# A change to a kernel

A Trainium2 kernel in raw Bass. Each change is traced through the code before it is run; then its result is given, and at the end why.

## The inputs

From the reference program:

~~~python
kernel_name = 'mk_vit_tower_d1_tok_img256_03ee64'
~~~

The reference program's inputs, by name, type and shape:

~~~text
x: float32 [4, 256, 56, 56]
L0_tok_w1: float32 [768, 256]
L0_tok_b1: float32 [768]
L0_tok_w2: float32 [256, 256]
L0_tok_b2: float32 [256]
L0_tok_pos_emb: float32 [7, 7]
L0_attn_qkv_w: float32 [256, 768]
L0_attn_qkv_b: float32 [768]
L0_attn_proj_w: float32 [256, 256]
L0_attn_proj_b: float32 [256]
L0_attn_rpb_table: float32 [127, 8]
L0_ffn_attention_mask: float32 [8, 1, 1, 4096]
L0_ffn_wr: float32 [256, 1]
L0_ffn_br: float32 [1]
L0_ffn_w1: float32 [256, 1024]
L0_ffn_b1: float32 [1024]
L0_ffn_w2: float32 [1024, 256]
L0_ffn_b2: float32 [256]
~~~

## The kernel

This version passes the check below. Parts that the changes do not touch are left out, as marked.

~~~python
from contextlib import ExitStack
import concourse.bass as bass
from concourse import mybir
ALU = mybir.AluOpType
ACT = mybir.ActivationFunctionType
AX = mybir.AxisListType
F32 = mybir.dt.float32
F32R = mybir.dt.float32r
B = 4
C = 256
CT = C // 128
SIDE = 56
N = SIDE * SIDE
NH = 8
DH = C // NH
WS = 4
GROUP = SIDE // 2 * WS
UNIT = 2 * GROUP
UNITS = B * N // UNIT
HALFROW = SIDE // 2
CH = 448
CHUNKS = B * N // CH
PER_IMAGE = N // CH
QT = 112
NQ = CH // QT
G = 2
HG = NH // G
FIRST = 64
KT = 1 + (N - FIRST) // 128
SLOTS = 5
STACK = 3 * DH
# ... lines 32 to 36 left out
EPS = 1e-5
def view(dram, offset, dims):
    return bass.AP(dram.tensor, offset, dims)
def setup_tables(nc, d):
    with ExitStack() as ctx:
        sb = lambda n, s, t=F32: ctx.enter_context(nc.sbuf_tensor(n, s, t))
        sem = lambda n: ctx.enter_context(nc.semaphore(n))
# ... lines 44 to 46 left out
        corner = sb("corner", [128, NH, 128])
# ... lines 48 to 59 left out
        def _(sp):
# ... lines 61 to 65 left out
            for v in range(4):
                for r in range(WS):
                    for p in range(WS):
                        src = view(d.pos_emb, (WS - 1 - r) * 7 + WS - 1 - p, [[0, 7], [7, WS], [1, WS]])
                        dst = table(v, (r * HALFROW + p) * GROUP,
# ... lines 71 to 83 left out
            for v in (2, 3):
                for r in range(WS):
                    for a, b in ((26, 24), (24, 26)):
                        dst = table(v, (r * HALFROW + a) * GROUP + b, [[GROUP, 2], [HALFROW, WS], [1, 2]])
# ... lines 88 to 123 left out
def window_attention(nc, d):
    with ExitStack() as ctx:
        sb = lambda n, s, t=F32: ctx.enter_context(nc.sbuf_tensor(n, s, t))
        ps = lambda n, s: ctx.enter_context(nc.psum_tensor(n, s, F32))
        sem = lambda n: ctx.enter_context(nc.semaphore(n))
# ... lines 129 to 132 left out
        ones = sb("ones", [GROUP, DH])
# ... lines 134 to 139 left out
        prob = [sb(f"prob{i}", [GROUP, NH, GROUP]) for i in range(2)]
# ... lines 141 to 147 left out
        consts_in, id_zero, id_set, ones_set, odd_in = (
            sem("consts_in"), sem("id_zero"), sem("id_set"), sem("ones_set"), sem("odd_in"))
# ... lines 150 to 160 left out
        def _(sp):
# ... lines 162 to 170 left out
            def pair(m, last_row):
# ... lines 172 to 175 left out
            def store(m, u):
                sp.wait_ge(o_kept, 4 * m + 2 * u + 2)
                sp.dma_start(d.a1[2 * m + u], oT[u][:, :, :]).then_inc(o_out[u], 16)
# ... lines 179 to 214 left out
        def _(pe):
# ... lines 216 to 218 left out
            def project(n, u):
                pe.wait_ge(x_in[u], 8 * (n - u) + 16)
                for job in range(2 * CT):
# ... lines 222 to 225 left out
                    for c in range(CT):
                        mm = nc.tensor.matmul(ps_q[:, job % 2, 0:UNIT], w[:, c, job * 128:(job + 1) * 128],
                                              xT[u][:, c, :], start=(c == 0), stop=(c == CT - 1))
                    mm.then_inc(qkv_ready, 1)
                for half in range(2):
                    pe.wait_ge(qk_kept, 2 * CT * n + 2 * CT - 1 + half)
                    for c in range(CT):
                        x = xT[u][:, c, half * GROUP:(half + 1) * GROUP]
                        mm = nc.tensor.matmul(ps_q[0:GROUP, half, 0:C], x, w[:, c, 2 * C:3 * C],
                                              start=(c == 0), stop=(c == CT - 1))
                    mm.then_inc(qkv_ready, 1)
            def scores(n, u, half):
                k = 2 * n + half
                pe.wait_ge(logit_ready, k)
                pe.wait_ge(qk_kept, 2 * CT * (n + 1))
                for c in range(CT):
                    for j in range(4):
                        rows = slice(32 * j, 32 * j + 32)
                        q = qk[u][rows, c, half * GROUP:(half + 1) * GROUP]
                        kk = qk[u][rows, CT + c, half * GROUP:(half + 1) * GROUP]
                        mm = nc.tensor.matmul(ps_s[:, j, c * GROUP:(c + 1) * GROUP], q, kk, start=True, stop=True)
                mm.then_inc(s_ready, 1)
            def weighted(n, u, half):
# ... lines 249 to 251 left out
                for h in range(NH):
                    mm = nc.tensor.transpose(ps_t[0:GROUP, h // 4, (h % 4) * GROUP:(h % 4 + 1) * GROUP],
# ... lines 254 to 262 left out
                for c in range(CT):
                    for j in range(4):
                        mm = nc.tensor.matmul(ps_t[32 * j:32 * j + 32, 0, (CT + c) * GROUP:(CT + c + 1) * GROUP],
                                              ones[:, :], probT[half][:, 2 * j + c, :], start=True, stop=True)
                mm.then_inc(o_ready, 1)
            def unit(n, u, more):
                scores(n, u, 1)
# ... lines 270 to 272 left out
                if more:
                    scores(n + 1, 1 - u, 0)
                weighted(n, u, 1)
            project(0, 0)
            scores(0, 0, 0)
            with pe.Fori(0, UNITS // 2 - 1) as m:
# ... lines 279 to 283 left out
        def _(dve):
            dve.wait_ge(consts_in, 16 * (3 + 2 * CT))
            def logits(n, u, half):
# ... lines 287 to 292 left out
                nc.vector.scalar_tensor_tensor(
                    out=logit[half][:, :, :].rearrange("p (j c) k -> p j (c k)", j=4),
                    in0=ps_s[:, :, 0:2 * GROUP], scalar=SCALE,
                    in1=table, op0=ALU.mult, op1=ALU.add).then_inc(logit_ready, 1)
                dve.wait_ge(logit_ready, k + 1)
                nc.vector.tensor_reduce(top[half][:, :], logit[half][:, :, :], AX.X, ALU.max).then_inc(top_ready, 1)
            def keep_v(n, u):
                for half in range(2):
                    dve.wait_ge(qkv_ready, JOBS * n + 2 * CT + 1 + half)
                    nc.vector.tensor_tensor(v[u][:, half, :], ps_q[0:GROUP, half, 0:C], bias_v[:, :],
                                            ALU.add).then_inc(v_kept, 1)
            def outputs(n, u, half):
# ... lines 305 to 311 left out
                dst = oT[u][:, :, :].rearrange("p c (r h k) -> p c h r k", r=WS, h=2)[:, :, half]
                for c in range(CT):
                    ins = nc.vector.tensor_tensor(
                        dst[:, c], ps_t[:, 0, c * GROUP:(c + 1) * GROUP].rearrange("p (r k) -> p r k", r=WS),
                        rden[:, c, :].rearrange("p (r k) -> p r k", r=WS), ALU.mult)
# ... lines 317 to 327 left out
            with dve.Fori(0, UNITS // 2 - 1) as m:
# ... lines 329 to 333 left out
        def _(act):
            act.wait_ge(consts_in, 16 * (3 + 2 * CT))
# ... lines 336 to 341 left out
            def exps(n, half):
                k = 2 * n + half
                act.wait_ge(shifted, k + 1)
                nc.scalar.activation(prob[half][:, :, :], logit[half][:, :, :], ACT.Exp).then_inc(prob_ready, 1)
# ... lines 346 to 360 left out
            with act.Fori(0, UNITS // 2 - 1) as m:
# ... lines 362 to 365 left out
def project_qkv(nc, d):
    with ExitStack() as ctx:
        sb = lambda n, s, t=F32: ctx.enter_context(nc.sbuf_tensor(n, s, t))
        ps = lambda n, s: ctx.enter_context(nc.psum_tensor(n, s, F32))
        sem = lambda n: ctx.enter_context(nc.semaphore(n))
        w_out = sb("w_out", [128, CT, C])
        w = sb("w_qkv2", [128, CT, 3 * C])
        bias_out = sb("bias_out", [QT, NQ, C])
        bias_v = sb("bias_v2", [QT, NQ, C])
        bias_col = sb("bias_col2", [128, 2 * CT])
        ident = sb("ident2", [128, 128])
        minus_half = sb("minus_half", [QT, NQ])
# ... lines 378 to 384 stand in the diff
        xnT = sb("xnT", [128, CT, CH])
        full = [sb(f"full{i}", [128, CH]) for i in range(2)]
        hi = [sb(f"hi{i}", [128, CH], F32R) for i in range(2)]
        lo = [sb(f"lo{i}", [128, CH], F32R) for i in range(2)]
        v = sb("v_rows", [QT, NQ, C])
        ps_h = ps("ps_h", [128, 2, 512])
# ... lines 391 to 393 left out
        consts_in, id_zero, id_set, half_set = sem("consts_in2"), sem("id_zero2"), sem("id_set2"), sem("half_set")
        a_in = [sem(f"a_in{i}") for i in range(2)]
        h_ready, h_kept, h_out = sem("h_ready"), sem("h_kept"), sem("h_out")
        stats_ready, mv_ready, veps_ready, rstd_ready, xn_ready = (
            sem("stats_ready"), sem("mv_ready"), sem("veps_ready"), sem("rstd_ready"), sem("xn_ready"))
        xT_ready, xT_kept, q_ready, full_ready, hi_ready, lo_ready, parts_out = (
            sem("xT_ready"), sem("xT_kept"), sem("q_ready"), sem("full_ready"), sem("hi_ready"), sem("lo_ready"),
# ... lines 401 to 407 stand in the diff
        def _(sp):
            sp.dma_start(w_out[:, :, :], d.w_tok_out.rearrange("(t p) n -> p t n", p=128)).then_inc(consts_in, 16)
            sp.dma_start(w[:, :, :], d.w_qkv.rearrange("(t p) n -> p t n", p=128)).then_inc(consts_in, 16)
            sp.dma_start(bias_col[:, :], d.b_qkv[0:2 * C].rearrange("(t p) -> p t", p=128),
                         allow_slow_non_contiguous=True).then_inc(consts_in, 16)
            sp.dma_start(bias_out[:, :, :], view(d.b_tok_out, 0, [[0, QT], [0, NQ], [1, C]])).then_inc(consts_in, 16)
            sp.dma_start(bias_v[:, :, :], view(d.b_qkv, 2 * C, [[0, QT], [0, NQ], [1, C]])).then_inc(consts_in, 16)
# ... lines 415 to 417 left out
            def stores(m):
                sp.wait_ge(h_kept, 2 * m + 2)
                sp.dma_start(d.h1[m], h1[:, :, :]).then_inc(h_out, 16)
# ... lines 421 to 429 left out
            with sp.Fori(0, CHUNKS // 2 - 1) as m2:
# ... lines 431 to 442 left out
        def _(pool):
            nc.gpsimd.memset(ident[:, :], 0.0).then_inc(id_zero, 1)
            pool.wait_ge(id_zero, 1)
            nc.gpsimd.affine_select(out=ident[:, :], in_=ident[:, :], compare_op=ALU.not_equal, fill=1.0, base=0,
                                    pattern=[[-1, 128]], channel_multiplier=1).then_inc(id_set, 1)
            nc.gpsimd.memset(minus_half[:, :], -0.5).then_inc(half_set, 1)
            pool.wait_ge(half_set, 1)
            def root(m):
                pool.wait_ge(veps_ready, m + 1)
                nc.gpsimd.tensor_tensor(rstd[:, :], veps[:, :], minus_half[:, :], ALU.pow).then_inc(rstd_ready, 1)
            def low(m, job):
                pool.wait_ge(hi_ready, QK * m + job + 1)
                pool.wait_ge(parts_out[job % 2], 32 * (QK // 2 * m + job // 2))
                nc.gpsimd.tensor_tensor(lo[job % 2][:, :], full[job % 2][:, :], hi[job % 2][:, :].bitcast(F32),
                                        ALU.subtract).then_inc(lo_ready, 1)
            root(0)
            with pool.Fori(0, CHUNKS - 1) as m:
# ... lines 460 to 465 left out
        def _(pe):
            pe.wait_ge(consts_in, 16 * 5)
            pe.wait_ge(id_set, 1)
            def hidden(m, i):
                pe.wait_ge(a_in[i], 16 * (m - i) + 32)
                pe.wait_ge(h_kept, 2 * m)
                for r in range(NQ):
                    for c in range(CT):
                        mm = nc.tensor.matmul(ps_h[0:QT, r // 2, (r % 2) * C:(r % 2 + 1) * C],
                                              aT[i][:, r // 2, c, (r % 2) * QT:(r % 2 + 1) * QT], w_out[:, c, :],
                                              start=(c == 0), stop=(c == CT - 1))
                    if r % 2:
                        mm.then_inc(h_ready, 1)
            def turn(m):
                pe.wait_ge(xn_ready, NQ * (m + 1))
                pe.wait_ge(xT_kept, CT * m)
                for c in range(CT):
                    for r in range(NQ):
                        mm = nc.tensor.transpose(ps_x[:, c, r * QT:(r + 1) * QT], xn[:, r, c * 128:(c + 1) * 128],
                                                 ident[0:QT, 0:QT])
                    mm.then_inc(xT_ready, 1)
            def project(m):
                pe.wait_ge(xT_kept, CT * (m + 1))
                for job in range(QK):
                    pe.wait_ge(full_ready, QK * m + job - job % 2)
                    for c in range(CT):
                        mm = nc.tensor.matmul(ps_q[:, job % 2, 0:CH], w[:, c, job * 128:(job + 1) * 128],
                                              xnT[:, c, :], start=(c == 0), stop=(c == CT - 1))
                    mm.then_inc(q_ready, 1)
                pe.wait_ge(v_kept, 2 * m)
                for r in range(NQ):
                    for c in range(CT):
                        mm = nc.tensor.matmul(ps_v[0:QT, r // 2, (r % 2) * C:(r % 2 + 1) * C],
                                              xnT[:, c, r * QT:(r + 1) * QT], w[:, c, 2 * C:3 * C],
                                              start=(c == 0), stop=(c == CT - 1))
                    if r % 2:
                        mm.then_inc(v_ready, 1)
# ... lines 503 to 507 left out
            with pe.Fori(0, CHUNKS // 2 - 1) as m2:
# ... lines 509 to 514 left out
        def _(dve):
            dve.wait_ge(consts_in, 16 * 5)
            def norm(m):
                dve.wait_ge(h_out, 16 * m)
                for a in range(2):
                    dve.wait_ge(h_ready, 2 * m + a + 1)
                    nc.vector.tensor_tensor(h1[:, 2 * a:2 * a + 2, :].rearrange("p r c -> p (r c)"), ps_h[0:QT, a, :],
                                            bias_out[:, 0:2, :].rearrange("p r c -> p (r c)"),
                                            ALU.add).then_inc(h_kept, 1)
# ... lines 524 to 539 stand in the diff
                    dve.wait_ge(q_ready, QK * m + job + 1)
                    dve.wait_ge(lo_ready, QK * m + job - job % 2)
                    if job < CT:
                        nc.vector.tensor_scalar(full[job % 2][:, :], ps_q[:, job % 2, 0:CH], bias_col[:, job:job + 1],
                                                SCALE, ALU.add, ALU.mult).then_inc(full_ready, 1)
                    else:
                        nc.vector.tensor_scalar(full[job % 2][:, :], ps_q[:, job % 2, 0:CH], bias_col[:, job:job + 1],
                                                None, ALU.add).then_inc(full_ready, 1)
                dve.wait_ge(v_out, 16 * m)
                for a in range(2):
                    dve.wait_ge(v_ready, 2 * m + a + 1)
                    nc.vector.tensor_tensor(v[:, 2 * a:2 * a + 2, :].rearrange("p r c -> p (r c)"), ps_v[0:QT, a, :],
                                            bias_v[:, 0:2, :].rearrange("p r c -> p (r c)"),
                                            ALU.add).then_inc(v_kept, 1)
            norm(0)
            with dve.Fori(0, CHUNKS - 1) as m:
# ... lines 556 to 559 left out
        def _(act):
            def keep_xT(m):
                act.wait_ge(v_ready, 2 * m)
                for c in range(CT):
                    act.wait_ge(xT_ready, CT * m + c + 1)
                    nc.scalar.activation(xnT[:, c, :], ps_x[:, c, 0:CH], ACT.Copy).then_inc(xT_kept, 1)
# ... lines 566 to 572 left out
            with act.Fori(0, CHUNKS - 1) as m:
# ... lines 574 to 576 left out
def full_attention(nc, d):
    with ExitStack() as ctx:
        sb = lambda n, s, t=F32: ctx.enter_context(nc.sbuf_tensor(n, s, t))
        ps = lambda n, s: ctx.enter_context(nc.psum_tensor(n, s, F32))
        sem = lambda n: ctx.enter_context(nc.semaphore(n))
        keys = [sb(f"keys{g}", [STACK + 1, HG, N], F32R) for g in range(G)]
        queries = [sb(f"queries{g}", [STACK + 1, HG, CH], F32R) for g in range(G)]
        values = [sb(f"values{g}", [128, KT, HG * DH]) for g in range(G)]
        corner = [sb(f"corner{g}", [128, 2, HG, 2 * QT], F32R) for g in range(G)]
# ... lines 586 to 592 stand in the diff
        rden = sb("rden3", [128, CH])
        out = [sb(f"out{i}", [128, CH]) for i in range(G)]
        ps_s = ps("ps_s3", [128, 2, 2, 512])
        ps_m = ps("ps_m", [128, 2, 512])
        ps_o = ps("ps_o", [128, 512])
        ps_d = ps("ps_d", [128, 512])
        s_ready, exp_done, tile_used = sem("s_ready3"), sem("exp_done"), sem("tile_used")
        m_ready, m_used = sem("m_ready"), sem("m_used")
        id_zero, id_set, idr_set, ones_set, row_set = (
            sem("id_zero3"), sem("id_set3"), sem("idr_set"), sem("ones_set3"), sem("row_set"))
        k_in, q_in = [sem(f"k_in{g}") for g in range(G)], [sem(f"q_in{g}") for g in range(G)]
        shift_ready, rows_ready, rows_kept, shift_in = (
            sem("shift_ready"), sem("rows_ready"), sem("rows_kept"), sem("shift_in"))
        tops_ready, den_ready, out_ready, out_out = sem("tops_ready"), sem("den_ready"), sem("out_ready"), [sem(f"out_out{g}") for g in range(G)]
        credits = sem("credits")
        HALVES = G * CHUNKS
        PAIRS = 2 * KT
        MAXES = HG * NQ * PER_IMAGE
        AHEAD = 2
        TILE_CREDIT = SLOTS - 1
        with nc.Block() as first:
            @first.vector
            def _(dve):
# ... lines 616 to 620 left out
                for g in range(G):
                    nc.vector.memset(keys[g][STACK:STACK + 1, :, :].bitcast(F32), 1.0).then_inc(credits, 1)
                dve.wait_ge(credits, G)
        block = ctx.enter_context(nc.Block())
        def keys_of(t):
            return (0, FIRST) if t == 0 else (FIRST + 128 * (t - 1), 128)
        @block.sync
        def _(sp):
            def scored(n, g):
                sp.wait_ge(s_ready, PAIRS * (2 * n + g - 1))
            def load_keys(b, g):
                if b is not FIRST_IMAGE:
                    scored(b * PER_IMAGE, g)
                for c in range(PER_IMAGE):
                    for row, part in ((0, 0), (DH, 1), (2 * DH, 0)):
                        src = d.k[b * PER_IMAGE + c, g, part].rearrange("(j d) n -> d j n", j=HG)
                        sp.dma_start(keys[g][row:row + DH, :, c * CH:(c + 1) * CH].bitcast(F32), src
                                     ).then_inc(k_in[g], 16)
            def load_values(b, g):
                if b is not FIRST_IMAGE:
                    sp.wait_ge(tile_used, TILE_CREDIT + KT * (2 * PER_IMAGE * b - 1 + g))
                cols = slice(g * HG * DH, (g + 1) * HG * DH)
                sp.dma_start(values[g][0:FIRST, 0, :], d.v_rows[b, 0:FIRST, cols]).then_inc(k_in[g], 16)
                sp.dma_start(values[g][:, 1:KT, :],
                             d.v_rows[b, FIRST:N, cols].rearrange("(t p) c -> p t c", p=128)).then_inc(k_in[g], 16)
                sp.wait_ge(k_in[g], 16 * (3 * PER_IMAGE + 2) * (b + 1))
            def load_queries(n, g, corner_or_zero):
                if n is not FIRST_IMAGE:
                    scored(n, g)
                for row, part in ((0, 0), (DH, 0), (2 * DH, 1)):
# ... lines 651 to 668 stand in the diff
            pool.wait_ge(id_zero, 1)
            nc.gpsimd.affine_select(out=ident[:, :], in_=ident[:, :], compare_op=ALU.not_equal, fill=1.0, base=0,
# ... lines 671 to 706 stand in the diff
                        j = 2 * pair + jj
                        o = ps_s[0:k, pair, jj, :]
                        last = t == KT - 1
                        mm = nc.tensor.matmul(o[:, 0:CH], keys[g][:, j, at:at + k], queries[g][:, j, :],
                                              start=True, stop=not last, skip_group_check=last)
                        if last:
                            for part in range(2):
# ... lines 714 to 750 stand in the diff
                        pe.wait_ge(rows_kept, h)
                    c, j, r = i // (HG * NQ), i // NQ % HG, i % NQ
                    pe.wait_ge(m_used, h * MAXES + i + 1)
                    o = ps_m[0:QT, i % 2, :]
                    q = queries[g][0:STACK, j, r * QT:(r + 1) * QT]
                    last = c == PER_IMAGE - 1 and r < 2
                    mm = nc.tensor.matmul(o[:, 0:CH], q, keys[g][0:STACK, j, c * CH:(c + 1) * CH],
                                          start=True, stop=not last, skip_group_check=last)
                    if last:
# ... lines 760 to 768 stand in the diff
                half(2 * n + 1, 1, n + 1, True, True)
                half(2 * n + 2, 0, n + 1, True, True)
            half(HALVES - 1, 1, 0, False, True)
            weigh(HALVES - 1, 1, KT - 1)
        @block.scalar
        def _(act):
            def half(h, g):
                for t in range(KT):
                    at, k = keys_of(t)
                    act.wait_ge(tile_used, h * KT + t)
                    for pair in range(2):
                        act.wait_ge(s_ready, h * PAIRS + 2 * t + pair + 1)
                        nc.scalar.activation(prob[0:k, t % SLOTS, 2 * pair:2 * pair + 2, :],
                                             ps_s[0:k, pair, :, 0:CH], ACT.Exp).then_inc(exp_done, 1)
            with act.Fori(0, CHUNKS) as n:
# ... lines 784 to 786 left out
        def _(dve):
            def maxima(h):
                for i in range(MAXES):
                    dve.wait_ge(m_ready, h * MAXES + i + 1)
                    nc.vector.tensor_reduce(tops[:, i % (HG * NQ), i // (HG * NQ):i // (HG * NQ) + 1],
                                            ps_m[0:QT, i % 2, 0:CH], AX.X, ALU.max).then_inc(m_used, 1)
                dve.wait_ge(m_used, AHEAD + (h + 1) * MAXES)
                nc.vector.tensor_reduce(shift[:, :], tops[:, :, :], AX.X, ALU.max, negate=True).then_inc(shift_ready, 1)
                dve.wait_ge(rows_ready, h + 1)
                dve.wait_ge(shift_in, 16 * h)
                nc.vector.tensor_copy(shift_rows[:, :], ps_m[0:HG * NQ, 0, 0:QT]).then_inc(rows_kept, 1)
            def outputs(h, g):
                dve.wait_ge(tile_used, TILE_CREDIT + KT * (h + 1))
                nc.vector.reciprocal(rden[:, :], ps_d[:, 0:CH]).then_inc(den_ready, 1)
# ... lines 801 to 806 stand in the diff
                outputs(2 * n, 0)
                maxima(2 * n + 2)
                outputs(2 * n + 1, 1)
                maxima(2 * n + 3)
            outputs(HALVES - 2, 0)
            outputs(HALVES - 1, 1)
def gated_ffn(nc, d):
    with ExitStack() as outer:
        osb = lambda n, s, t=F32: outer.enter_context(nc.sbuf_tensor(n, s, t))
        xnT = osb("xnT4", [128, CHUNKS, CT, CH])
        gate = osb("gate", [QT, B, PER_IMAGE * NQ])
        coef = osb("coef", [QT, B, PER_IMAGE * NQ])
# ... lines 819 to 821 left out
def project_out(nc, d, xnT, gate):
    with ExitStack() as ctx:
        sb = lambda n, s, t=F32: ctx.enter_context(nc.sbuf_tensor(n, s, t))
        ps = lambda n, s: ctx.enter_context(nc.psum_tensor(n, s, F32))
        sem = lambda n: ctx.enter_context(nc.semaphore(n))
        w = sb("w_proj", [128, CT, C])
        bias = sb("bias_proj", [QT, NQ, C])
        w_gate = sb("w_gate", [QT, C])
        b_gate = sb("b_gate", [QT, 1])
        ident = sb("ident4", [128, 128])
        minus_half = sb("minus_half4", [QT, NQ])
        aT = [sb(f"aT4{i}", [128, G, CH]) for i in range(2)]
        h1 = [sb(f"h1b{i}", [QT, NQ, C]) for i in range(2)]
# ... lines 835 to 841 stand in the diff
        base = sb("base", [QT, NQ, C])
        product = sb("product", [QT, NQ, C])
        dots = sb("dots", [QT, NQ])
        ps_h = ps("ps_h4", [128, 2, 512])
        ps_x = ps("ps_x4", [128, 2, 512])
        consts_in, id_zero, id_set, half_set = sem("consts_in4"), sem("id_zero4"), sem("id_set4"), sem("half_set4")
        a_in = [sem(f"a_in4{i}") for i in range(2)]
        biased, h_ready, h_kept = sem("biased"), sem("h_ready4"), sem("h_kept4")
        stats_ready, mv_ready, veps_ready, rstd_ready, xn_ready = (
            sem("stats_ready4"), sem("mv_ready4"), sem("veps_ready4"), sem("rstd_ready4"), sem("xn_ready4"))
# ... lines 852 to 858 stand in the diff
            sp.dma_start(w[:, :, :], d.w_proj.rearrange("(t p) n -> p t n", p=128)).then_inc(consts_in, 16)
            sp.dma_start(bias[:, :, :], view(d.b_proj, 0, [[0, QT], [0, NQ], [1, C]])).then_inc(consts_in, 16)
            sp.dma_start(w_gate[:, :], view(d.w_gate, 0, [[0, QT], [1, C]])).then_inc(consts_in, 16)
            sp.dma_start(b_gate[:, :], view(d.b_gate, 0, [[0, QT], [1, 1]])).then_inc(consts_in, 16)
            def load(m, i):
                for g in range(G):
                    sp.dma_start(aT[i][:, g, :], d.a2[2 * m + g]).then_inc(a_in[i], 16)
                sp.dma_start(h1[i][:, :, :], d.h1[m]).then_inc(a_in[i], 16)
            def store(m):
                sp.wait_ge(base_ready, m + 1)
                sp.dma_start(d.base[m], base[:, :, :]).then_inc(base_out, 16)
            load(0, 0)
            load(1, 1)
# ... lines 872 to 879 stand in the diff
            store(CHUNKS - 1)
            sp.wait_ge(base_out, 16 * CHUNKS)
            sp.wait_ge(gate_ready, CHUNKS)
            for b in range(B):
                sp.dma_start(d.gate[b].rearrange("(i p) -> p i", p=QT), gate[:, b, :],
                             allow_slow_non_contiguous=True).then_inc(gate_out, 16)
            sp.wait_ge(gate_out, 16 * B)
        @block.gpsimd
        def _(pool):
            nc.gpsimd.memset(ident[:, :], 0.0).then_inc(id_zero, 1)
            pool.wait_ge(id_zero, 1)
            nc.gpsimd.affine_select(out=ident[:, :], in_=ident[:, :], compare_op=ALU.not_equal, fill=1.0, base=0,
                                    pattern=[[-1, 128]], channel_multiplier=1).then_inc(id_set, 1)
            nc.gpsimd.memset(minus_half[:, :], -0.5).then_inc(half_set, 1)
            pool.wait_ge(half_set, 1)
            pool.wait_ge(consts_in, 64)
            def add_bias(m, i):
                pool.wait_ge(a_in[i], 24 * (m - i) + 48)
                pool.wait_ge(h_kept, 2 * m)
                nc.gpsimd.tensor_tensor(h1b[:, :, :], h1[i][:, :, :], bias[:, :, :], ALU.add).then_inc(biased, 1)
            def root(m):
                pool.wait_ge(veps_ready, m + 1)
                nc.gpsimd.tensor_tensor(rstd[:, :], veps[:, :], minus_half[:, :], ALU.pow).then_inc(rstd_ready, 1)
            def add_base(m):
                pool.wait_ge(xn_ready, NQ * (m + 1))
                pool.wait_ge(base_out, 16 * m)
                nc.gpsimd.tensor_tensor(base[:, :, :], h2[:, :, :], xn[:, :, :], ALU.add).then_inc(base_ready, 1)
            add_bias(0, 0)
            with pool.Fori(0, CHUNKS // 2 - 1) as m2:
# ... lines 909 to 919 left out
        def _(pe):
            pe.wait_ge(consts_in, 64)
            pe.wait_ge(id_set, 1)
            def hidden(m, i):
                pe.wait_ge(a_in[i], 24 * (m - i) + 48)
                pe.wait_ge(h_kept, 2 * m)
                for r in range(NQ):
                    for c in range(CT):
                        mm = nc.tensor.matmul(ps_h[0:QT, r // 2, (r % 2) * C:(r % 2 + 1) * C],
                                              aT[i][:, c, r * QT:(r + 1) * QT], w[:, c, :],
                                              start=(c == 0), stop=(c == CT - 1))
                    if r % 2:
                        mm.then_inc(h_ready, 1)
            def turn(m):
                pe.wait_ge(xn_ready, NQ * (m + 1))
                pe.wait_ge(xT_kept, CT * m)
                for c in range(CT):
                    for r in range(NQ):
                        mm = nc.tensor.transpose(ps_x[:, c, r * QT:(r + 1) * QT], xn[:, r, c * 128:(c + 1) * 128],
                                                 ident[0:QT, 0:QT])
                    mm.then_inc(xT_ready, 1)
            hidden(0, 0)
            with pe.Fori(0, CHUNKS // 2 - 1) as m2:
# ... lines 943 to 950 left out
        def _(act):
            with act.Fori(0, CHUNKS) as m:
                for c in range(CT):
                    act.wait_ge(xT_ready, CT * m + c + 1)
                    nc.scalar.activation(xnT[:, m, c, :], ps_x[:, c, 0:CH], ACT.Copy).then_inc(xT_kept, 1)
        @block.vector
        def _(dve):
            dve.wait_ge(consts_in, 64)
            def norm(m, gates):
                dve.wait_ge(biased, m + 1)
                dve.wait_ge(base_ready, m)
                for a in range(2):
                    dve.wait_ge(h_ready, 2 * m + a + 1)
                    nc.vector.tensor_tensor(h2[:, 2 * a:2 * a + 2, :].rearrange("p r c -> p (r c)"), ps_h[0:QT, a, :],
                                            h1b[:, 2 * a:2 * a + 2, :].rearrange("p r c -> p (r c)"),
                                            ALU.add).then_inc(h_kept, 1)
# ... lines 967 to 982 stand in the diff
                    nc.vector.tensor_tensor_reduce(product[:, r, :], xn[:, r, :], w_gate[:, :], 1.0, 0.0, ALU.mult,
                                                   ALU.add, dots[:, r:r + 1]).then_inc(dots_ready, 1)
                dve.wait_ge(dots_ready, NQ * (m + 1))
                nc.vector.tensor_scalar(gates, dots[:, :], b_gate[:, 0:1], None, ALU.add).then_inc(gate_ready, 1)
            flat = gate[:, :, :].rearrange("p b i -> p (b i)")
            with dve.Fori(0, CHUNKS) as m:
                norm(m, flat[:, bass.ds(m * NQ, NQ)])
def rank_gates(nc, d, gate, coef):
    with ExitStack() as ctx:
        sb = lambda n, s, t=F32: ctx.enter_context(nc.sbuf_tensor(n, s, t))
        sem = lambda n: ctx.enter_context(nc.semaphore(n))
        TILES = N // QT
        row = [sb(f"gate_row{i}", [QT, N]) for i in range(B)]
# ... lines 996 to 1001 left out
        row_in = [sem(f"row_in{b}") for b in range(B)]
# ... lines 1003 to 1008 left out
        def _(sp):
            for b in range(B):
# ... lines 1011 to 1018 left out
        def _(dve):
# ... lines 1020 to 1022 left out
            for b in range(B):
# ... lines 1024 to 1027 left out
                for i in range(TILES):
                    a, z = i * QT, (i + 1) * QT
                    mine = own[:, i:i + 1]
                    def tally(lo, hi, op, slot):
                        nc.vector.tensor_scalar(hits[:, slot, lo:hi], row[b][:, lo:hi], mine, 0.0, op, ALU.add,
# ... lines 1033 to 1041 left out
                    nc.vector.scalar_tensor_tensor(out=hits[:, 3, a:z], in0=row[b][:, a:z], scalar=mine,
                                                   in1=earlier[:, :], op0=ALU.is_equal, op1=ALU.mult,
                                                   accum_out=count[:, i, 3:4]).then_inc(counted, 1)
                dve.wait_ge(counted, OPS * (b + 1))
                nc.vector.tensor_reduce(rank[:, :], count[:, :, :], AX.X, ALU.add).then_inc(ranked, 1)
# ... lines 1047 to 1049 left out
                nc.vector.tensor_tensor(coef[:, b, :], own[:, :], kept[:, :], ALU.mult).then_inc(coef_ready, 1)
                dve.wait_ge(coef_ready, b + 1)
def ffn(nc, d, xnT, coef):
    with ExitStack() as ctx:
        sb = lambda n, s, t=F32: ctx.enter_context(nc.sbuf_tensor(n, s, t))
        ps = lambda n, s: ctx.enter_context(nc.psum_tensor(n, s, F32))
        sem = lambda n: ctx.enter_context(nc.semaphore(n))
# ... lines 1057 to 1062 left out
        hT = sb("hT", [128, HT, CH])
# ... lines 1064 to 1068 left out
        consts_in, h_ready, h_kept = sem("consts_in5"), sem("h_ready5"), sem("h_kept5")
        y_ready, y_kept, coefs_set, out_ready, out_out = (
# ... lines 1071 to 1073 left out
        def _(sp):
            sp.dma_start(w_up[:, :, :], d.w_up.rearrange("(t p) n -> p t n", p=128)).then_inc(consts_in, 16)
            sp.dma_start(w_down[:, :, :], d.w_down.rearrange("(t p) n -> p t n", p=128)).then_inc(consts_in, 16)
            sp.dma_start(b_up[:, :], d.b_up.rearrange("(t p) -> p t", p=128),
                         allow_slow_non_contiguous=True).then_inc(consts_in, 16)
            sp.dma_start(b_down[:, :, :], view(d.b_down, 0, [[0, QT], [0, 2], [1, C]])).then_inc(consts_in, 16)
            def load(m, i):
                sp.dma_start(base[i][:, :, :], d.base[m]).then_inc(base_in[i], 16)
            def store(m):
                sp.wait_ge(out_ready, NQ * (m + 1))
                sp.dma_start(d.out[m].rearrange("(i p) c -> p i c", p=QT), out[:, :, :]).then_inc(out_out, 16)
            load(0, 0)
            load(1, 1)
            with sp.Fori(0, CHUNKS // 2 - 1) as m2:
                for i in range(2):
                    store(2 * m2 + i)
                    load(2 * m2 + i + 2, i)
            store(CHUNKS - 2)
            store(CHUNKS - 1)
            sp.wait_ge(out_out, 16 * CHUNKS)
        @block.tensor
        def _(pe):
            pe.wait_ge(consts_in, 64)
            def up(m, t):
# ... lines 1098 to 1101 left out
                for c in range(CT):
                    mm = nc.tensor.matmul(ps_h[:, t % 4, 0:CH], w_up[:, c, t * 128:(t + 1) * 128], xnT[:, m, c, :],
                                          start=(c == 0), stop=(c == CT - 1))
                mm.then_inc(h_ready, 1)
            def down(m, r):
                pe.wait_ge(h_kept, HT * (m + 1))
                pe.wait_ge(y_kept, NQ * m)
                for t in range(HT):
                    mm = nc.tensor.matmul(ps_y[0:QT, r, 0:C], hT[:, t, r * QT:(r + 1) * QT], w_down[:, t, :],
# ... lines 1111 to 1127 left out
        def _(dve):
            dve.wait_ge(consts_in, 64)
            flat = coef[:, :, :].rearrange("p b i -> p (b i)")
            def chunk(m, i):
                dve.wait_ge(out_ready, NQ * m)
                nc.vector.tensor_copy(coefs[:, :], flat[:, bass.ds(m * NQ, NQ)]).then_inc(coefs_set, 1)
                dve.wait_ge(coefs_set, m + 1)
                dve.wait_ge(base_in[i], 8 * (m - i) + 16)
                dve.wait_ge(out_out, 16 * m)
                for r in range(NQ):
                    dve.wait_ge(y_ready, NQ * m + r + 1)
                    nc.vector.tensor_tensor(y[:, r, :], ps_y[0:QT, r, 0:C], b_down[:, 0, :], ALU.add).then_inc(y_kept, 1)
                for r in range(NQ):
                    dve.wait_ge(y_kept, NQ * m + r + 1)
                    nc.vector.scalar_tensor_tensor(out=out[:, r, :], in0=y[:, r, :], scalar=coefs[:, r:r + 1],
                                                   in1=base[i][:, r, :], op0=ALU.mult, op1=ALU.add
                                                   ).then_inc(out_ready, 1)
# ... lines 1145 to 1155 left out
    d.corner = scratch("corner_parts", [G, 128, 2, HG, 128])
    d.no_corner = scratch("no_corner", [G, 128, 2, HG, 128])
    d.a1 = scratch("window_out", [UNITS, 128, CT, UNIT])
    d.h1 = scratch("hidden1", [CHUNKS, QT, NQ, C])
# ... lines 1160 to 1163 left out
    d.a2 = scratch("attention_out", [G * CHUNKS, 128, CH])
# ... lines 1165 to 1214 left out
~~~

## The check

Each version is built for the chip and then run in the instruction-level simulator with its race detector on. The run must end, and the outputs must be finite and agree with the reference within bounds. A version can fail by a data race, a semaphore race, a deadlock, NaN or inf, wrong values, a read of memory that it has not written, or a refusal by the build. The simulator fills memory that was never written with NaN and refuses most reads of bytes that still belong to an earlier tile.

## Change 1, to the kernel above

~~~diff
--- before.py
+++ after.py
@@ -378,7 +378,8 @@
         aT = [sb(f"aT{i}", [128, 2, CT, UNIT]) for i in range(2)]
         h1 = sb("h1", [QT, NQ, C])
         stats = sb("stats", [QT, NQ, 6])
-        mv = sb("mv", [QT, NQ, 2])
+        both = sb("both", [QT, NQ, 2])
+        apart, mean, within, between = (sb(n, [QT, NQ]) for n in ("apart", "mean", "within", "between"))
         veps = sb("veps", [QT, NQ])
         rstd = sb("rstd", [QT, NQ])
         xn = sb("xn", [QT, NQ, C])
@@ -401,7 +402,6 @@
             [sem(f"parts_out{i}") for i in range(2)])
         v_ready, v_kept, v_out = sem("v_ready"), sem("v_kept2"), sem("v_out")
         block = ctx.enter_context(nc.Block())
-        CONSTS = 16 * 5
         QK = 2 * CT
         SCALE = float(DH) ** -0.5
         @block.sync
@@ -524,16 +524,21 @@
                 dve.wait_ge(h_kept, 2 * m + 2)
                 for r in range(NQ):
                     nc.vector.bn_stats(stats[:, r, :], h1[:, r, :]).then_inc(stats_ready, 1)
-                for r in range(NQ):
-                    dve.wait_ge(stats_ready, NQ * m + r + 1)
-                    dve.wait_ge(consts_in, CONSTS)
-                    nc.vector.bn_aggr(mv[:, r, :], stats[:, r, :]).then_inc(mv_ready, 1)
-                dve.wait_ge(mv_ready, NQ * (m + 1))
-                nc.vector.tensor_scalar(veps[:, :], mv[:, :, 1], EPS, None, ALU.add).then_inc(veps_ready, 1)
+                dve.wait_ge(stats_ready, NQ * (m + 1))
+                nc.vector.tensor_tensor(both[:, :, :], stats[:, :, 1:3], stats[:, :, 4:6], ALU.add).then_inc(mv_ready, 1)
+                nc.vector.tensor_tensor(apart[:, :], stats[:, :, 1], stats[:, :, 4], ALU.subtract).then_inc(mv_ready, 1)
+                dve.wait_ge(mv_ready, 5 * m + 2)
+                nc.vector.tensor_scalar(mean[:, :], both[:, :, 0], 0.5, None, ALU.mult).then_inc(mv_ready, 1)
+                nc.vector.tensor_scalar(within[:, :], both[:, :, 1], 1.0 / C, EPS, ALU.mult,
+                                        ALU.add).then_inc(mv_ready, 1)
+                nc.vector.scalar_tensor_tensor(out=between[:, :], in0=apart[:, :], scalar=0.25, in1=apart[:, :],
+                                               op0=ALU.mult, op1=ALU.mult).then_inc(mv_ready, 1)
+                dve.wait_ge(mv_ready, 5 * (m + 1))
+                nc.vector.tensor_tensor(veps[:, :], within[:, :], between[:, :], ALU.add).then_inc(veps_ready, 1)
                 dve.wait_ge(rstd_ready, m + 1)
                 dve.wait_ge(xT_ready, CT * m)
                 for r in range(NQ):
-                    nc.vector.tensor_scalar(xn[:, r, :], h1[:, r, :], mv[:, r, 0:1], rstd[:, r:r + 1],
+                    nc.vector.tensor_scalar(xn[:, r, :], h1[:, r, :], mean[:, r:r + 1], rstd[:, r:r + 1],
                                             ALU.subtract, ALU.mult).then_inc(xn_ready, 1)
             def keep(m):
                 for job in range(QK):
@@ -586,7 +591,7 @@
         prob = sb("prob", [128, SLOTS, HG, CH])
         ident = sb("ident3", [128, 128])
         ident_r = sb("ident_r", [128, 128], F32R)
-        ones = sb("ones3", [128, DH])
+        ones = sb("ones3", [128, 2, DH])
         tops = sb("tops", [QT, HG * NQ, PER_IMAGE])
         shift = sb("shift", [QT, HG * NQ])
         shift_rows = sb("shift_rows", [HG * NQ, QT], F32R)
@@ -651,18 +656,34 @@
                     sp.dma_start(queries[g][row:row + DH, :, :].bitcast(F32),
                                  d.q[n, g, part].rearrange("(j d) n -> d j n", j=HG)).then_inc(q_in[g], 16)
                 sp.dma_start(corner[g][:, :, :, 0:128].bitcast(F32), corner_or_zero[g]).then_inc(q_in[g], 16)
-            def image(b, first_chunk):
+            def shifts(h, g):
+                sp.wait_ge(rows_kept, h + 1)
+                sp.dma_start(queries[g][STACK:STACK + 1, :, :].rearrange("p j n -> p (j n)").bitcast(F32),
+                             shift_rows[:, :].bitcast(F32)).then_inc(shift_in, 16)
+            def store(h, g):
+                sp.wait_ge(out_ready, h + 1)
+                sp.dma_start(d.a2[h], out[g][:, :]).then_inc(out_out[g], 16)
+            def chunk(b, n, first_of_image, corner_or_zero):
                 for g in range(G):
-                    load_keys(b, g)
-                    load_values(b, g)
-                    load_queries(first_chunk, g, d.corner)
+                    if first_of_image:
+                        load_keys(b, g)
+                        load_values(b, g)
+                    load_queries(n, g, corner_or_zero)
+                    if n is not FIRST_IMAGE:
+                        store(2 * n - 2 + g, g)
+                    shifts(2 * n + g, g)
+            FIRST_IMAGE = 0
+            chunk(FIRST_IMAGE, FIRST_IMAGE, True, d.corner)
+            with sp.Fori(1, PER_IMAGE) as c:
+                chunk(FIRST_IMAGE, c, False, d.no_corner)
+            with sp.Fori(1, B) as b:
+                chunk(b, b * PER_IMAGE, True, d.corner)
                 with sp.Fori(1, PER_IMAGE) as c:
-                    for g in range(G):
-                        load_queries(b * PER_IMAGE + c, g, d.no_corner)
-            FIRST_IMAGE = 0
-            image(FIRST_IMAGE, FIRST_IMAGE)
-            with sp.Fori(1, B) as b:
-                image(b, b * PER_IMAGE)
+                    chunk(b, b * PER_IMAGE + c, False, d.no_corner)
+            for g in range(G):
+                store(HALVES - G + g, g)
+            for g in range(G):
+                sp.wait_ge(out_out[g], 16 * CHUNKS)
         @block.gpsimd
         def _(pool):
             nc.gpsimd.memset(ident[:, :], 0.0).then_inc(id_zero, 1)
@@ -671,36 +692,17 @@
                                     pattern=[[-1, 128]], channel_multiplier=1).then_inc(id_set, 1)
             pool.wait_ge(id_set, 1)
             nc.gpsimd.tensor_copy(ident_r[:, :], ident[:, :]).then_inc(idr_set, 1)
-            nc.gpsimd.memset(ones[:, :], 1.0).then_inc(ones_set, 1)
+            nc.gpsimd.memset(ones[:, 1, :], 1.0).then_inc(ones_set, 1)
             for g in range(G):
                 nc.gpsimd.memset(corner[g][:, :, :, 128:2 * QT].bitcast(F32), 0.0).then_inc(ones_set, 1)
-            def shifts(h, g):
-                pool.wait_ge(rows_kept, h + 1)
-                pool.wait_ge(id_set, 1)
-                pool.dma_start(queries[g][STACK:STACK + 1, :, :].rearrange("p j n -> p (j n)").bitcast(F32),
-                               shift_rows[:, :].bitcast(F32)).then_inc(shift_in, 16)
-            def store(h, g):
-                pool.wait_ge(out_ready, h + 1)
-                pool.wait_ge(id_set, 1)
-                pool.dma_start(d.a2[h], out[g][:, :]).then_inc(out_out[g], 16)
-            shifts(0, 0)
-            shifts(1, 1)
-            with pool.Fori(0, CHUNKS - 1) as n:
-                store(2 * n, 0)
-                shifts(2 * n + 2, 0)
-                store(2 * n + 1, 1)
-                shifts(2 * n + 3, 1)
-            store(HALVES - 2, 0)
-            store(HALVES - 1, 1)
-            for g in range(G):
-                pool.wait_ge(out_out[g], 16 * CHUNKS)
         @block.tensor
         def _(pe):
             pe.wait_ge(idr_set, 1)
-            pe.wait_ge(ones_set, 1 + G)
-            def scores(h, g, t):
+            pe.wait_ge(ones_set, 4 + 2 * G)
+            def scores(h, g, t, spread):
                 at, k = keys_of(t)
                 for pair in range(2):
+                    spread()
                     i = 2 * t + pair
                     pe.wait_ge(exp_done, h * PAIRS + i + 1)
                     for jj in range(2):
@@ -714,37 +716,40 @@
                                 mm = nc.tensor.matmul(o[:, 0:2 * QT], ident_r[:, :], corner[g][:, part, j, :],
                                                       start=False, stop=part == 1, skip_group_check=True)
                     mm.then_inc(s_ready, 1)
-            def weigh(h, g, t):
-                at, k = keys_of(t)
+            def weigh(h, g, t, spread=None):
                 pe.wait_ge(exp_done, AHEAD + h * PAIRS + 2 * t + 2)
                 if t == 0:
                     pe.wait_ge(out_ready, h)
-                    pe.wait_ge(idr_set, 1)
-                for dst, use in ((ps_o, None), (ps_d, ones)):
-                    for j in range(HG):
-                        lhs = ones[0:k, :] if use is not None else values[g][0:k, t, j * DH:(j + 1) * DH]
-                        mm = nc.tensor.matmul(dst[j * DH:(j + 1) * DH, 0:CH], lhs, prob[0:k, t % SLOTS, j, :],
-                                              start=(t == 0), stop=(t == KT - 1))
+                for j in range(HG):
+                    mm = nc.tensor.matmul(ps_o[j * DH:(j + 1) * DH, 0:CH], values[g][:, t, j * DH:(j + 1) * DH],
+                                          prob[:, t % SLOTS, j, :], start=(t == 0), stop=(t == KT - 1))
+                if spread:
+                    spread()
+                for j in range(HG):
+                    mm = nc.tensor.matmul(ps_d[j * DH:(j + 1) * DH, 0:CH], ones[:, int(t > 0), :],
+                                          prob[:, t % SLOTS, j, :], start=(t == 0), stop=(t == KT - 1))
                 mm.then_inc(tile_used, 1)
             def turn(h):
                 pe.wait_ge(shift_ready, h + 1)
                 nc.tensor.transpose(ps_m[0:HG * NQ, 0, 0:QT], shift[:, :], ident[0:QT, 0:QT]).then_inc(rows_ready, 1)
             def half(h, g, chunk_next, has_next, has_before):
                 pe.wait_ge(shift_in, 16 * (h + 1))
-                done = 0
+                done = [0]
+                def spread(n=1):
+                    if has_next and done[0] < min(MAXES, STEP * (t + 1 - LEAD)):
+                        maxima(h + 1, 1 - g, chunk_next, done[0], done[0] + n)
+                        done[0] += n
                 for t in range(KT):
-                    scores(h, g, t)
+                    scores(h, g, t, spread)
                     if t > 0:
-                        weigh(h, g, t - 1)
+                        weigh(h, g, t - 1, spread)
                     elif has_before:
-                        weigh(h - 1, 1 - g, KT - 1)
-                    if has_next and t >= LEAD:
-                        upto = min(MAXES, done + STEP)
-                        maxima_of(h + 1, 1 - g, chunk_next, done, upto)
-                        done = upto
+                        weigh(h - 1, 1 - g, KT - 1, spread)
+                    spread()
+                    spread()
                     if has_next and t == TURN_AT:
                         turn(h + 1)
-            def maxima_of(h, g, chunk, a, b):
+            def maxima(h, g, chunk, a, b):
                 for i in range(a, b):
                     if i == 0:
                         pe.wait_ge(q_in[g], 64 * (chunk + 1))
@@ -760,9 +765,9 @@
                         mm = nc.tensor.matmul(o[:, CH - 128:CH], corner[g][:, 0, j, r * QT:(r + 1) * QT],
                                               ident_r[:, :], start=False, stop=True, skip_group_check=True)
                     mm.then_inc(m_ready, 1)
-            LEAD, STEP = 3, 6
-            TURN_AT = LEAD + -(-MAXES // STEP) + 1
-            maxima_of(0, 0, 0, 0, MAXES)
+            LEAD, STEP = 2, 6
+            TURN_AT = LEAD + -(-MAXES // STEP)
+            maxima(0, 0, 0, 0, MAXES)
             turn(0)
             half(0, 0, 0, True, False)
             with pe.Fori(0, CHUNKS - 1) as n:
@@ -801,6 +806,11 @@
                 dve.wait_ge(den_ready, h + 1)
                 dve.wait_ge(out_out[g], 8 * (h - g))
                 nc.vector.tensor_tensor(out[g][:, :], ps_o[:, 0:CH], rden[:, :], ALU.mult).then_inc(out_ready, 1)
+            nc.vector.memset(ones[0:FIRST, 0, :], 1.0).then_inc(ones_set, 1)
+            nc.vector.memset(ones[FIRST:128, 0, :], 0.0).then_inc(ones_set, 1)
+            nc.vector.memset(prob[FIRST:128, 0, :, :], 0.0).then_inc(ones_set, 1)
+            for g in range(G):
+                nc.vector.memset(values[g][FIRST:128, 0, :], 0.0).then_inc(ones_set, 1)
             maxima(0)
             maxima(1)
             with dve.Fori(0, CHUNKS - 1) as n:
@@ -835,7 +845,8 @@
         h1b = sb("h1_biased", [QT, NQ, C])
         h2 = sb("h2", [QT, NQ, C])
         stats = sb("stats4", [QT, NQ, 6])
-        mv = sb("mv4", [QT, NQ, 2])
+        both = sb("both4", [QT, NQ, 2])
+        apart, mean, within, between = (sb(n, [QT, NQ]) for n in ("apart4", "mean4", "within4", "between4"))
         veps = sb("veps4", [QT, NQ])
         rstd = sb("rstd4", [QT, NQ])
         xn = sb("xn4", [QT, NQ, C])
@@ -852,7 +863,6 @@
         xT_ready, xT_kept, base_ready, base_out = (
             sem("xT_ready4"), sem("xT_kept4"), sem("base_ready"), sem("base_out"))
         dots_ready, gate_ready, gate_out = sem("dots_ready"), sem("gate_ready"), sem("gate_out")
-        CONSTS = 64
         block = ctx.enter_context(nc.Block())
         @block.sync
         def _(sp):
@@ -872,8 +882,8 @@
             with sp.Fori(0, CHUNKS // 2 - 1) as m2:
                 for i in range(2):
                     m = 2 * m2 + i
+                    sp.wait_ge(biased, m + 1)
                     sp.wait_ge(h_ready, 2 * m + 2)
-                    sp.wait_ge(biased, m + 1)
                     load(m + 2, i)
                     store(m)
             store(CHUNKS - 2)
@@ -967,16 +977,21 @@
                 dve.wait_ge(h_kept, 2 * m + 2)
                 for r in range(NQ):
                     nc.vector.bn_stats(stats[:, r, :], h2[:, r, :]).then_inc(stats_ready, 1)
-                for r in range(NQ):
-                    dve.wait_ge(stats_ready, NQ * m + r + 1)
-                    dve.wait_ge(consts_in, CONSTS)
-                    nc.vector.bn_aggr(mv[:, r, :], stats[:, r, :]).then_inc(mv_ready, 1)
-                dve.wait_ge(mv_ready, NQ * (m + 1))
-                nc.vector.tensor_scalar(veps[:, :], mv[:, :, 1], EPS, None, ALU.add).then_inc(veps_ready, 1)
+                dve.wait_ge(stats_ready, NQ * (m + 1))
+                nc.vector.tensor_tensor(both[:, :, :], stats[:, :, 1:3], stats[:, :, 4:6], ALU.add).then_inc(mv_ready, 1)
+                nc.vector.tensor_tensor(apart[:, :], stats[:, :, 1], stats[:, :, 4], ALU.subtract).then_inc(mv_ready, 1)
+                dve.wait_ge(mv_ready, 5 * m + 2)
+                nc.vector.tensor_scalar(mean[:, :], both[:, :, 0], 0.5, None, ALU.mult).then_inc(mv_ready, 1)
+                nc.vector.tensor_scalar(within[:, :], both[:, :, 1], 1.0 / C, EPS, ALU.mult,
+                                        ALU.add).then_inc(mv_ready, 1)
+                nc.vector.scalar_tensor_tensor(out=between[:, :], in0=apart[:, :], scalar=0.25, in1=apart[:, :],
+                                               op0=ALU.mult, op1=ALU.mult).then_inc(mv_ready, 1)
+                dve.wait_ge(mv_ready, 5 * (m + 1))
+                nc.vector.tensor_tensor(veps[:, :], within[:, :], between[:, :], ALU.add).then_inc(veps_ready, 1)
                 dve.wait_ge(rstd_ready, m + 1)
                 dve.wait_ge(xT_ready, CT * m)
                 for r in range(NQ):
-                    nc.vector.tensor_scalar(xn[:, r, :], h2[:, r, :], mv[:, r, 0:1], rstd[:, r:r + 1],
+                    nc.vector.tensor_scalar(xn[:, r, :], h2[:, r, :], mean[:, r:r + 1], rstd[:, r:r + 1],
                                             ALU.subtract, ALU.mult).then_inc(xn_ready, 1)
                 for r in range(NQ):
                     dve.wait_ge(xn_ready, NQ * m + r + 1)
~~~

### Trace

1. The hunks, in order.
 - `project_qkv` buffers: `mv` is replaced by `both`, `apart`, `mean`, `within` and `between`, and `CONSTS` is dropped.
 - `norm`: `bn_aggr` is replaced by five DVE ops on `mv_ready`, then `veps`. `xn` reads `mean`.
 - `full_attention` buffer: `ones` becomes [128, 2, 32].
 - SP: `shifts` and `store` move from Pool to SP, and `image` becomes `chunk`.
 - Pool: the DMAs are removed and only `ones[:, 1, :]` is set.
 - PE: the wait becomes `ones_set` at 4 + 2G. `scores` and `weigh` take `spread`, and `weigh` uses all 128 partitions.
 - PE `half`: maxima are issued one at a time by `spread`. `LEAD` is 2 and `TURN_AT` loses its `+ 1`.
 - DVE: new memsets of `ones`, `prob` and `values`.
 - `project_out`: the same norm rewrite, and two SP waits are swapped.

2. Norm rewrite. Does the `mv_ready` count hold? Per m there are two increments, then a wait at `5 * m + 2`, then three more, then a wait at `5 * (m + 1)`. For m = 0 the waits are 2 and 5; for m = 13 they are 67 and 70. All increments come from DVE, a strict FIFO engine. Each read of `both` and `apart` follows the first wait, and each read of `within` and `between` follows the second. `mean` is complete at the second wait, before `xn` reads it.

3. Norm arithmetic. The code treats slots 1 and 4 as the means of two halves, and slots 2 and 5 as their summed squares. Then mean = (m1 + m2) / 2 and variance = (s1 + s2) / 256 + (m1 − m2)² / 4. That is correct for two equal halves if the slots mean this. The Trainium skill does not say what `bn_stats` writes. No two-input operand lies in PSUM, and both inputs of each op start at partition 0. The formula is consistent.

4. `ones_set`. Pool gives 1 + 2 = 3. DVE gives 1 + 1 + 1 + 2 = 5. The PE wait is 4 + 2·2 = 8, the full total, so no partial mix of increments can meet it.

5. `weigh` at t = 0 with all partitions. Who writes rows 64 to 127? `values[g][FIRST:128, 0, :]` and `prob[FIRST:128, 0, :, :]` are memset to 0.0 by DVE, and PE waits for that. In tile 0 `load_values` writes only `values[g][0:FIRST, 0, :]`, so the zero rows stay. Slot 0 of `prob` is later rewritten by t = 5, 10, 15 and 20 with finite exponentials. At the next half's t = 0 those rows are stale but finite, and they meet zero rows in `values` and in `ones[:, 0, :]`. The product is 0. ACT's t = 5 write to slot 0 waits on `tile_used`, which PE raises only after the memsets. This closes.

6. SP order. Does a `store` or `shifts` block a load that PE needs?
 - n = 0, g = 0: loads, then `shifts(0, 0)` waits `rows_kept` 1. PE's `maxima(0, 0, 0, 0, MAXES)` and `turn(0)` need only the g = 0 loads.
 - n = 0, g = 1: loads, then `shifts(1, 1)` waits `rows_kept` 2, which comes from the maxima and turn inside `half(0, ...)`. That half needs `shift_in` 16, already issued.
 - n = 1, g = 0: `load_queries` waits for half 0's scores. `store(0, 0)` waits for `weigh(0, 0, 24)` at t = 0 of half 1.
 - b = 1, n = 7, g = 1: `load_values` waits for weighs through half 13. The last of these is issued at t = 0 of half 14, which needs `shifts(14, 0)`, issued just before on SP. `spread` cannot call maxima before t = 2, so that weigh is ahead of them.
 The SP order alone creates no cycle.

7. `spread` against `TURN_AT`. The constants are HG = 4, NQ = 4 and PER_IMAGE = 7, so MAXES = 112. KT = 1 + 3072 // 128 = 25. `TURN_AT = LEAD + -(-MAXES // STEP)` = 2 + 19 = 21. Are all 112 maxima issued by the end of t = 21?
 - `scores` has `spread()` inside `for pair in range(2)`: 2 calls.
 - `weigh` has `if spread:` / `spread()` outside its j loops: 1 call.
 - `half` then has `spread()` twice: 2 calls.
 That makes 5 calls per t, each with n = 1, so at most 5 maxima per t. The bound `STEP * (t + 1 - LEAD)` allows 6 per t.

8. First trips in `half(0, 0, 0, True, False)`.
 - t = 0: the bound is −6, so none.
 - t = 1: the bound is 0, so none.
 - t = 2: the bound is 6, and five calls bring `done` to 5.
 - t = 3: the bound is 12, and `done` becomes 10.
 - t = 12: the bound is 66, and `done` becomes 55.
 - t = 21: the bound is min(112, 120) = 112, and `done` becomes 20 · 5 = 100.
 The bound never stops a call here; the number of calls is what limits the rate. Then `if has_next and t == TURN_AT:` issues `turn(1)` with 12 maxima still unissued.

9. Can `turn(1)` proceed? Its first line is `pe.wait_ge(shift_ready, h + 1)`, here 2. DVE raises `shift_ready` to 2 only in `maxima(1)`, after its loop over all 112 values of i, each behind `dve.wait_ge(m_ready, h * MAXES + i + 1)`. PE has incremented `m_ready` 112 times for half 0 and 100 times for half 1, giving 212. At i = 100 DVE waits for 213. The next `mm.then_inc(m_ready, 1)` stands on PE behind the wait in `turn(1)`. PE waits for DVE and DVE waits for PE.

10. Could another increment free it? The printed increments of `m_ready` are in PE's `maxima` alone, and of `shift_ready` in DVE's `maxima` alone. The starting credits are partly in left-out lines, but the waits `AHEAD + (h + 1) * MAXES` on `m_used` and `TILE_CREDIT + ...` on `tile_used` show where they go. The removed form issued 6 maxima per t from t = 3, reaching 112 at t = 21 and turning at 23, so it had no such gap. SP stands at `shifts(1, 1)` waiting for `rows_kept` 2, and ACT runs out of scores after t = 21. Nothing remains that can move.

11. Remaining places. The SP `shifts` write to row STACK of `queries[g]` follows the `scored` wait in `load_queries`, so the half that last read that row is finished. The swapped waits in `project_out` are both still taken before `load`. Neither fails.

12. Weighing. The memsets, the norm rewrite and the SP order close. The spread count does not: five calls per t against a `TURN_AT` computed for six leaves maxima 100 to 111 behind a wait that needs them. This is met in the first half of attention on every schedule, before any attention output is stored. The forecast is a hang.

Verdict before the run: it deadlocks (chance of passing: 2 in 100).

### Result

The version deadlocked.

~~~text
DeadlockException: Deadlock detected!
simulate(): machine quiescent with 53 timeline(s) still parked — deadlock:
  core 0 I-1948: parked on SemWait { wait: SyncWait { sync_type: semaphore, id: 177, ant_name: Some("rows_kept"), wait_mode: sem_ge_imm, wait_value: Some(2), wait_reg: None }, receive_overhead_ns: 0 }
  core 0 I-3120: parked on SemWait { wait: SyncWait { sync_type: semaphore, id: 175, ant_name: Some("shift_ready"), wait_mode: sem_ge_imm, wait_value: Some(2), wait_reg: None }, receive_overhead_ns: 29 }
  core 0 I-5786: parked on SemWait { wait: SyncWait { sync_type: semaphore, id: 161, ant_name: Some("s_ready3"), wait_mode: sem_ge_reg, wait_
~~~

## Trying a fix

Steps 7 to 9 found it: five `spread()` calls per t against `STEP` 6. `shift_ready` at 2 is the wait of `turn(1)`, issued with 100 of 112 maxima; `rows_kept` at 2 is `shifts(1, 1)`. The message is cut inside the `s_ready3` line. A sixth call per t restores the count that `TURN_AT` assumes.

~~~diff
--- before.py
+++ after.py
@@ -748,4 +748,5 @@
                     spread()
                     spread()
+                    spread()
                     if has_next and t == TURN_AT:
                         turn(h + 1)
~~~

Six calls per t from t = 2 meet the bound exactly and reach 112 at t = 20, one step before `turn` at 21. Setting `STEP` to 5 instead would give `TURN_AT` 25, which no t below `KT` meets. The patch adds no wait or buffer. What remains is what the hang hid: the slot meaning of `bn_stats`, the zero rows of tile 0, and the SP order across images. Each traces clean, so a pass is likely. Chance of passing: 87 in 100.

The patched version passed the check.

The run confirms that a sixth call per t lets every half turn; the patched version was not run on a chip. The patch cures the fault: all 112 maxima stand ahead of `turn` on PE. It gives up no part of the change. `TURN_AT` at 24 would be another place, since five calls per t reach 112 by t = 24. The memsets, the norm and the SP order passed only together, so none is proven alone.

## Why change 1 failed

The rule comes from the code: whatever a wait needs from its own queue must be issued ahead of it on that queue. Before the change `half` issued the maxima in batches of `STEP`, so the constant that placed the turn also set the number issued: the last batch went out at t = 21 and the turn came at t = 23. The Trainium skill's hang-debugging page names unsatisfiable semaphore waits as a cause of hangs, so a chip would hang too (not run).

The trace in hindsight. The forecast was right. Steps 7 to 9 decided it, and DVE's wait for 213 against 212 recounts correctly.

Step 8 is false in "The bound never stops a call here": at t = 0 and t = 1 the bound is −6 and 0 and stops every call. Only from t = 2 does the number of calls limit the rate. Step 7's "5 calls per t" is also one too many at t = 0 of half 0, where `has_before` is False and `weigh` is skipped; the bound stops those calls anyway, so the count of 100 stands.

Step 3 is loose in "their summed squares": its variance formula is right only if slots 2 and 5 hold each half's sum of squared deviations from that half's own mean.

Step 10 leaned on starting credits in left-out lines; the parked `shift_ready` wait at 2 bears its conclusion out. The passing result of the patched version settles the doubts of steps 2 to 6 for the simulator, including what the `bn_stats` slots hold and the SP order.

To carry over. When a batch of issued work is split into single calls spread through a loop, count the calls per trip against the step constant that fixes the later wait's position, and confirm that the whole total is issued ahead of that wait on the same queue.
